# A change to a kernel

A Trainium2 kernel in Tile. Each change is traced through the code before it is run; then its result is given, and at the end why.

## The inputs

From the reference program:

~~~python
kernel_name = 'mk_flamingo_gated_d2_seqx_r4_493b93'
~~~

The reference program's inputs, by name, type and shape:

~~~text
x: float32 [4, 512, 512]
ctx_2048: float32 [4, 512, 512]
g_xattn: float32 [2]
g_ffn: float32 [2]
L0_xattn_wq: float32 [512, 512]
L0_xattn_bq: float32 [512]
L0_xattn_wkv: float32 [1024, 512]
L0_xattn_bkv: float32 [1024]
L0_xattn_wp: float32 [512, 512]
L0_xattn_bp: float32 [512]
L0_ffn_gate_w: float32 [512, 8]
L0_ffn_w1: float32 [8, 512, 448]
L0_ffn_w2: float32 [8, 448, 512]
L0_ffn_w3: float32 [8, 512, 448]
L0_ffn_sw1: float32 [512, 448]
L0_ffn_sw2: float32 [448, 512]
L0_ffn_sw3: float32 [512, 448]
L0_ffn_expert_bias: float32 [8]
L1_xattn_ln_w: float32 [512]
L1_xattn_ln_b: float32 [512]
L1_xattn_wq: float32 [2048, 512]
L1_xattn_wq_scale: float32 []
L1_xattn_q_in_scale: float32 [512]
L1_xattn_wqx: float32 [2048, 512]
L1_xattn_wqx_scale: float32 []
L1_xattn_qx_in_scale: float32 [512]
L1_xattn_wk: float32 [1024, 512]
L1_xattn_wk_scale: float32 []
L1_xattn_k_in_scale: float32 [512]
L1_xattn_wv: float32 [1024, 512]
L1_xattn_wv_scale: float32 []
L1_xattn_v_in_scale: float32 [512]
L1_xattn_w_kv_x: float32 [2048, 512]
L1_xattn_qln_w: float32 [128]
L1_xattn_qln_b: float32 [128]
L1_xattn_kln_w: float32 [128]
L1_xattn_kln_b: float32 [128]
L1_xattn_qxln_w: float32 [128]
L1_xattn_qxln_b: float32 [128]
L1_xattn_kxln_w: float32 [128]
L1_xattn_kxln_b: float32 [128]
L1_xattn_wproj: float32 [512, 4096]
L1_xattn_proj_w_scale: float32 []
L1_xattn_proj_in_scale: float32 []
L1_xattn_proj_smooth: float32 [4096]
L1_ffn_w_gate_up: float32 [2816, 512]
L1_ffn_w_down: float32 [512, 1408]
L1_ffn_norm_weight: float32 [512]
~~~

## The kernel

This version passes the check below. Parts that the changes do not touch are left out, as marked.

~~~python
import math
from contextlib import ExitStack
from functools import partial
import concourse.bass as bass
import concourse.tile as tile
from concourse import mybir
from concourse.bass import ts
from concourse.masks import make_identity
from concourse._compat import with_exitstack
F32 = mybir.dt.float32
BF = mybir.dt.bfloat16
F32R = mybir.dt.float32r
# ... lines 13 to 16 left out
AX = mybir.AxisListType
PSUM = bass.MemoryType.PSUM
P = 128
B, S, D = 4, 512, 512
T = B * S
NT = T // P
TB = S // P
KC = D // P
EPS = 1e-5
# ... lines 26 to 28 left out
E, HID, HC = 8, 448, 112
NHC = HID // HC
SLOTS = (2 * T + E * (P - 1)) // P
G, HPG, D1 = 8, 2, 128
FP8_MAX = 448.0
NP = G // 2
HP = 2 * HPG
F, FCH = 1408, 352
NF = F // P
_COLS = [
# ... lines 39 to 43 left out
_ROWS = [
# ... lines 45 to 48 left out
    out, at = {}, 0
# ... lines 50 to 53 left out
COLS, NCOLS = _offsets(_COLS)
ROWS, NROWS = _offsets(_ROWS)
class Kernel:
    def __init__(self, ctx, tc, a, out):
        self.tc, self.nc, self.a, self.out = tc, tc.nc, a, out
        self.flip = 0
        nc = self.nc
        const = ctx.enter_context(tc.tile_pool(name="const", bufs=1))
        self.const = const
        self.small = ctx.enter_context(tc.tile_pool(name="small", bufs=4))
        self.x = const.tile([P, NT, D], F32, name="x_res")
        xv = a["x"].rearrange("(n p) d -> p n d", p=P)
        self.pcol = const.tile([P, NCOLS], F32, name="pcol_sb")
        self.rows = const.tile([P, NROWS], F32, name="rows_sb")
        nc.sync.dma_start(self.pcol, a["pcol"])
        nc.sync.dma_start(self.rows, a["rows"].partition_broadcast(P))
        for b in range(B):
            nc.sync.dma_start(self.x[:, ts(b, TB), :], xv[:, ts(b, TB), :])
        self.ident = const.tile([P, P], F32, name="ident")
        make_identity(nc, self.ident)
        self.identb = const.tile([P, P], BF, name="identb")
        nc.vector.tensor_copy(self.identb, self.ident)
        self.ones = const.tile([P, P], F32, name="ones")
        nc.gpsimd.memset(self.ones, 1.0)
        self.neghalf = const.tile([P, 8], F32, name="neghalf")
        nc.gpsimd.memset(self.neghalf, -0.5)
        self.tg = const.tile([P, 4], F32, name="tg")
        nc.scalar.activation(self.tg, self.row("gates"), AF.Tanh)
    def col(self, name):
        lo, hi = COLS[name]
        return self.pcol[:, lo:hi]
    def row(self, name):
        lo, hi = ROWS[name]
        return self.rows[:, lo:hi]
# ... lines 88 to 102 left out
    def layernorm(self, pairs):
        nc, n = self.nc, len(pairs)
        mv = self.small.tile([P, n, 2], F32, tag="ln_mv")
        for i, (_, src) in enumerate(pairs):
            st = self.small.tile([P, 6], F32, tag="ln_st")
            nc.vector.bn_stats(st, src)
            nc.vector.bn_aggr(mv[:, i, :], st)
        rstd = self.small.tile([P, n], F32, tag="ln_rstd")
        self.rsqrt_eps(rstd, mv[:, :, 1], n)
        for i, (dst, src) in enumerate(pairs):
            nc.vector.tensor_scalar(
                dst, src, mv[:, i, 0:1], rstd[:, i : i + 1], ALU.subtract, ALU.mult
            )
    def int8_scales(self, s, r, amax):
        nc = self.nc
        nc.vector.tensor_scalar(s, amax, 1.0 / 127.0, 1e-8, ALU.mult, ALU.max)
        nc.vector.reciprocal(r, s)
    def absmax(self, out, src):
        self.nc.vector.tensor_reduce(out, src, AX.X, ALU.max, apply_absolute_value=True)
    def round_codes(self, out, src, r, tmp):
        nc = self.nc
        nc.vector.tensor_scalar(tmp, src, r, MAGIC, ALU.mult, ALU.add)
        nc.vector.tensor_scalar(out, tmp, -MAGIC, None, ALU.add)
    def round_e4m3(self, out, y, e, c, t):
        nc = self.nc
        nc.vector.tensor_scalar(e, y.bitcast(U16), 0x7F80, None, ALU.bitwise_and)
# ... lines 129 to 139 stand in the diff
    def later(self, ticks, step):
        self.due.setdefault(self.now + ticks, []).append(step)
    def fill(self, steps, every):
        self.steps, self.every = list(steps), every
    def tick(self):
        for step in self.due.pop(self.now, []):
            step()
        if self.steps and self.now % self.every == 0:
            self.steps.pop(0)()
        self.now += 1
    def fill_all(self):
        while self.steps:
            self.steps.pop(0)()
# ... lines 153 to 155 left out
def xattn_int8(k):
    nc, tc, a = k.nc, k.tc, k.a
    HG = KC
    with ExitStack() as ctx:
        wpool = ctx.enter_context(tc.tile_pool(name="a_w", bufs=1))
        p1 = ctx.enter_context(tc.tile_pool(name="a_1", bufs=1))
        p2 = ctx.enter_context(tc.tile_pool(name="a_2", bufs=2))
        p4 = ctx.enter_context(tc.tile_pool(name="a_4", bufs=4))
        p5 = ctx.enter_context(tc.tile_pool(name="a_5", bufs=5))
        p6 = ctx.enter_context(tc.tile_pool(name="a_6", bufs=6))
        dram = ctx.enter_context(
            tc.tile_pool(name="a_d", bufs=2, space=bass.MemoryType.DRAM)
        )
        ps_m = ctx.enter_context(tc.tile_pool(name="a_psm", bufs=2, space=PSUM))
        ps_s = ctx.enter_context(tc.tile_pool(name="a_pss", bufs=2, space=PSUM))
        ps_t = ctx.enter_context(tc.tile_pool(name="a_pst", bufs=2, space=PSUM))
        ps_o = ctx.enter_context(tc.tile_pool(name="a_pso", bufs=2, space=PSUM))
        scale = 1.0 / math.sqrt(DH0)
# ... lines 174 to 186 left out
        k.slots = tc.dram_tile([SLOTS * P, D], F32, name="slots_in")
# ... lines 188 to 191 left out
        def coded_weight(name):
            am = k.small.tile([P, KC], F32, tag="w_am")
            ws = []
# ... lines 195 to 202 left out
            codes = p1.tile([P, KC, D], BF, tag="a_xc", name=f"codes_{name}")
# ... lines 204 to 207 left out
                pt = ps_m.tile([P, D], BF, tag="ps_m", name=f"ptw_{name}{ic}")
# ... lines 209 to 212 left out
        wqT, sq = coded_weight("wq")
# ... lines 214 to 217 left out
        pb = ps_m.tile([P, D], F32, tag="ps_m", name="sp_rows")
# ... lines 219 to 237 left out
        def prepare(b):
            ctxT = ctxTs.pop(b)
# ... lines 240 to 244 left out
            def codes():
                xns = [
                    p6.tile([P, D], F32, tag="a_tmp", name=f"a_xn{b}_{t}") for t in range(TB)
                ]
                k.layernorm([(xn, k.x[:, b * TB + t, :]) for t, xn in enumerate(xns)])
                am = k.small.tile([P, TB], F32, tag="x_am")
                for t, xn in enumerate(xns):
                    k.absmax(am[:, t : t + 1], xn)
                rx = k.small.tile([P, TB], F32, tag="x_r")
                k.int8_scales(sx, rx, am)
                for t, xn in enumerate(xns):
                    k.round_codes(xc[:, t, :], xn, rx[:, t : t + 1], xn)
            def value(t):
                pv = ps_m.tile([P, D], F32, tag="ps_m")
# ... lines 259 to 265 left out
                pt = ps_m.tile([P, S], BF, tag="ps_m")
# ... lines 267 to 270 left out
                pb = ps_m.tile([P, S], F32, tag="ps_m")
# ... lines 272 to 282 left out
                pk = ps_m.tile([P, S], F32, tag="ps_m")
# ... lines 284 to 292 left out
                pq = ps_m.tile([P, S], F32, tag="ps_m")
# ... lines 294 to 304 left out
        def attend(line, b, oc, qk, of, batch):
# ... lines 306 to 326 left out
            def turn(h, qt):
                half = qt // 2
                if qt % 2 == 0:
                    got["pT", h, half] = p6.tile(
# ... lines 331 to 337 left out
            def weigh(half):
                pTs = [got.pop(("pT", h, half)) for h in range(4)]
                po = ps_o.tile([P, 2 * P], F32, tag="ps_o")
# ... lines 341 to 347 left out
            def codes(qt):
                pt = ps_m.tile([P, D], F32, tag="ps_m")
                for c in range(KC):
                    nc.tensor.transpose(pt[:, ts(c, P)], batch["oT", c][:, ts(qt, P)], k.ident)
                rs = k.small.tile([P, H0], F32, tag="a_rs")
                nc.vector.reciprocal(rs, sums[:, qt, :])
                o = p6.tile([P, D], F32, tag="a_tmp")
                nc.vector.tensor_tensor(
                    o.rearrange("p (h d) -> p h d", d=DH0),
                    pt.rearrange("p (h d) -> p h d", d=DH0),
                    rs[:, :, None].to_broadcast([P, H0, DH0]),
                    ALU.mult,
                )
                am = k.small.tile([P, 1], F32, tag="o_am")
                k.absmax(am, o)
                so = k.small.tile([P, 1], F32, tag="o_s")
                ro = k.small.tile([P, 1], F32, tag="o_r")
                k.int8_scales(so, ro, am)
                c8 = p2.tile([P, D], BF, tag="a_oc")
                k.round_codes(c8, o, ro, o)
                got["c8", qt] = c8, so
            def project(qt):
                c8, so = got.pop(("c8", qt))
                pt = ps_m.tile([P, D], BF, tag="ps_m")
# ... lines 372 to 375 left out
                pp = ps_m.tile([P, D], F32, tag="ps_m")
# ... lines 377 to 397 left out
        line = Line()
        of, steps = prepare(0)
        qk, more = heads(0, 0, of)
        for step in steps + more:
            step()
        for b in range(B):
            batch = {}
            for oc in range(HG):
                now, now_of = qk, of
                if oc + 1 < HG:
                    qk, steps = heads(b, oc + 1, of)
                elif b + 1 < B:
                    load_ctx(b + 1)
                    of, steps = prepare(b + 1)
                    qk, more = heads(b + 1, 0, of)
                    steps = steps + more
                else:
                    steps = []
                line.fill(steps, 1)
# ... lines 417 to 429 stand in the diff
        ps_o = ctx.enter_context(tc.tile_pool(name="m_pso", bufs=2, space=PSUM))
        rows_in = k.slots
        rows_out = tc.dram_tile([SLOTS * P, D], F32, name="slots_out")
        w13 = [p1.tile([P, KC, 2, HID], F32, name=f"m_w13_{j}") for j in range(2)]
        w2 = [p1.tile([HC, NHC, D], F32, name=f"m_w2_{j}") for j in range(2)]
        def load_shared():
            nc.sync.dma_start(w13[1], a["sw13"])
            nc.sync.dma_start(w2[1], a["sw2"])
        gw = p1.tile([P, KC, E], F32, name="gate_w")
        nc.sync.dma_start(gw, a["gate_w"].rearrange("(c p) e -> p c e", p=P))
        load_shared()
# ... lines 441 to 448 left out
        iota_s = iota([1, SLOTS], "iota_s", [[1, SLOTS]])
        before = p1.tile([P, P], F32, name="before")
        nc.gpsimd.affine_select(
            before, k.ones, pattern=[[1, P]], compare_op=ALU.is_gt, fill=0.0, base=0,
            channel_multiplier=-1,
        )
        csum = [p1.tile([P, 8 + NT, E], F32, name=f"csum{j}") for j in range(2)]
        esum = [p1.tile([P, 4 + E], F32, name=f"esum{j}") for j in range(2)]
        for j in range(2):
            nc.gpsimd.memset(csum[j], 0.0)
            nc.gpsimd.memset(esum[j], 0.0)
# ... lines 460 to 470 stand in the diff
                pt = ps_m.tile([P, S], F32, tag="ps_m")
                for t in range(TB):
                    nc.tensor.transpose(pt[:, ts(t, P)], xn[b][:, t, ts(c, P)], k.ident)
                k.evac(xT[b][:, c, :], pt)
            pg = ps_m.tile([P, TB, E], F32, tag="ps_m")
            for t in range(TB):
                for c in range(KC):
                    nc.tensor.matmul(
                        pg[:, t, :], lhsT=xT[b][:, c, ts(t, P)], rhs=gw[:, c, :],
                        start=(c == 0), stop=(c == KC - 1),
# ... lines 481 to 487 stand in the diff
                for half, pp in enumerate((pu, pw)):
                    for c in range(KC):
                        nc.tensor.matmul(
                            pp, lhsT=w13[1][:, c, half, ts(m, HC)], rhs=xT[b][:, c, :],
                            start=(c == 0), stop=(c == KC - 1),
                        )
                sl = p4.tile([P, S], F32, tag="m_row", name=f"m_sl{b}_{m}")
                nc.scalar.activation(sl[:HC], pu, AF.Silu)
                nc.vector.tensor_tensor(h[:, m, :], sl[:HC], pw, ALU.mult)
            for t in range(TB):
                po = ps_o.tile([P, D], F32, tag="ps_o")
                for m in range(NHC):
                    nc.tensor.matmul(
                        po, lhsT=h[:, m, ts(t, P)], rhs=w2[1][:, m, :],
                        start=(m == 0), stop=(m == NHC - 1),
# ... lines 503 to 510 stand in the diff
            return p1.tile([P, NT, E], F32, name=name)
        def by_token(name):
            return p1.tile([P, NT], F32, name=name)
        mx = by_token("r_mx")
        nc.vector.tensor_reduce(mx, lg, AX.X, ALU.max)
        sc = by_expert("r_sc")
        nc.vector.tensor_tensor(sc, lg, bc(mx), ALU.subtract)
        nc.scalar.activation(sc, sc, AF.Exp)
        sm = by_token("r_sm")
        nc.vector.tensor_reduce(sm, sc, AX.X, ALU.add)
        nc.vector.reciprocal(sm, sm)
        nc.vector.tensor_tensor(sc, sc, bc(sm), ALU.mult)
        sel = by_expert("r_sel")
        nc.vector.tensor_tensor(
            sel, sc, k.row("e_bias")[:, None, :].to_broadcast([P, NT, E]), ALU.add
        )
        iota_b = iota8[:, None, :].to_broadcast([P, NT, E])
        hots = []
        for r in range(2):
# ... lines 530 to 534 left out
            first = by_token(f"r_first{r}")
# ... lines 536 to 543 left out
        pt = ps_m.tile([P, 2, NT, E], F32, tag="ps_m", name="r_counts")
# ... lines 545 to 547 left out
        src = 0
# ... lines 549 to 562 left out
        src = 0
# ... lines 564 to 582 left out
        for r, hot in enumerate(hots):
# ... lines 584 to 586 left out
            nc.vector.tensor_reduce(pos, at, AX.X, ALU.add)
            posi = p1.tile([P, NT], I32, name=f"r_posi{r}")
            nc.vector.tensor_copy(posi, pos)
            where.append(posi)
            nc.vector.tensor_tensor(at, hot, sc, ALU.mult)
            s = by_token(f"r_s{r}")
            nc.vector.tensor_reduce(s, at, AX.X, ALU.add)
            score.append(s)
        def at_rows(of, r, n):
            return bass.IndirectOffsetOnAxis(ap=where[r][:, n : n + 1], axis=0)
        scatters = []
        for n in range(NT):
            for r in range(2):
                row = p4.tile([P, D], F32, tag="m_row", name=f"m_row{n}_{r}")
                nc.vector.tensor_scalar(
                    row, xn[n // TB][:, n % TB, :], score[r][:, n : n + 1], None, ALU.mult
                )
                scatters.append(
                    nc.gpsimd.indirect_dma_start(rows_in, at_rows(where, r, n), row, None).ins
# ... lines 606 to 611 stand in the diff
                owners[:, s : s + 1], engines=(mybir.EngineType.SP,), min_val=0, max_val=E - 1,
                skip_runtime_bounds_check_because="it is at most E - 1 by construction",
# ... lines 614 to 621 stand in the diff
                    mybir.DependencyInfo(mybir.DependencyClass.Sync, mybir.DependencyReason.DATA),
                    reason="any of them may write a row of the slot",
                )
            got["work", s] = work
        def load_down(s):
            nc.sync.dma_start(w2[s % 2], a["w2"][got["e", s]], cond=got["new", s])
        def turn_in(s):
            work = got["work", s]
            pt = ps_m.tile([P, KC, P], F32, tag="ps_m")
            for c in range(KC):
                nc.tensor.transpose(pt[:, c, :], work[:, 0, ts(c, P)], k.ident)
            k.evac(work[:, 1, :].rearrange("p (c t) -> p c t", c=KC), pt)
        def up(s):
            work, w = got["work", s], w13[s % 2]
            pu = ps_h.tile([P, HID], F32, tag="ps_h")
            pw = ps_h.tile([P, HID], F32, tag="ps_h")
            for c in range(KC):
                for half, pp in enumerate((pu, pw)):
                    nc.tensor.matmul(
                        pp, lhsT=work[:, 1, ts(c, P)], rhs=w[:, c, half, :],
                        start=(c == 0), stop=(c == KC - 1),
                    )
            nc.scalar.activation(work[:, 2, 0:HID], pu, AF.Silu)
            nc.vector.tensor_tensor(work[:, 2, 0:HID], work[:, 2, 0:HID], pw, ALU.mult)
        def turn_hidden(s):
            work = got["work", s]
            pt = ps_m.tile([P, NHC, P], F32, tag="ps_m")
            for m in range(NHC):
                nc.tensor.transpose(pt[:HC, m, :], work[:, 2, ts(m, HC)], k.ident)
            k.evac(work[:HC, 3, :].rearrange("p (c t) -> p c t", c=NHC), pt[:HC])
        def down(s):
            work, w = got.pop(("work", s)), w2[s % 2]
            po = ps_o.tile([P, D], F32, tag="ps_o")
            for m in range(NHC):
                nc.tensor.matmul(
                    po, lhsT=work[:HC, 3, ts(m, P)], rhs=w[:, m, :],
                    start=(m == 0), stop=(m == NHC - 1),
# ... lines 659 to 665 stand in the diff
        turn_in(0)
        up(0)
        turn_in(1)
        for s in range(SLOTS):
            if s + 1 < SLOTS:
                up(s + 1)
            turn_hidden(s)
            if s + 2 < SLOTS:
                load(s + 2)
                turn_in(s + 2)
# ... lines 676 to 711 stand in the diff
        nc.gpsimd.tensor_tensor(hl[:, 1, :], raw, hl[:, 0, :].bitcast(F32), ALU.subtract)
        nc.sync.dma_start(to, hl.bitcast(F32))
    def fetch(pool, of):
        raw = pool.tile([P, 512], F32, tag="s_raw")
        nc.sync.dma_start(raw, of)
        return raw
# ... lines 718 to 745 stand in the diff
        p2 = ctx.enter_context(tc.tile_pool(name="g_2", bufs=2))
        p3 = ctx.enter_context(tc.tile_pool(name="g_3", bufs=3))
        p4 = ctx.enter_context(tc.tile_pool(name="g_4", bufs=4))
        p5 = ctx.enter_context(tc.tile_pool(name="g_5", bufs=5))
        p6 = ctx.enter_context(tc.tile_pool(name="g_6", bufs=6))
        ps_p = ctx.enter_context(tc.tile_pool(name="g_psp", bufs=2, space=PSUM))
        ps_s = ctx.enter_context(tc.tile_pool(name="g_pss", bufs=2, space=PSUM))
# ... lines 753 to 763 stand in the diff
            ws2[name] = p1.tile([P, 1], F32, name=f"{name}2")
            nc.vector.tensor_tensor(ws2[name], ws[name], ws[name], ALU.mult)
            nc.vector.tensor_scalar(ws2[name], ws2[name], 1.0 / D1, None, ALU.mult)
# ... lines 767 to 801 stand in the diff
                w = p6.tile([P, 2, 512], F32R, tag="g_w", name=f"g_w{source}{tag}_{c}")
                nc.sync.dma_start(w.bitcast(F32), scratch[source][i, :, c])
                made.append(w)
# ... lines 805 to 822 stand in the diff
            kT = p2.tile([P, 2, S], F32, tag="g_kT", name=f"g_kT{tag}")
            v = p2.tile([P, TB, 2 * D1], F32, tag="g_v", name=f"g_v{tag}")
            got = {}
            def multiply_q(t):
                if t == 0:
                    got["q"] = load_w("qx" if src else "q", i, tag)
                pq = ps_p.tile([P, HP, D1], F32, tag="ps_p")
                for c in range(KC):
                    for half in range(2):
                        nc.tensor.matmul(
                            pq, lhsT=sources[1 if src else 0][:, c, ts(t, P)],
                            rhs=got["q"][c][:, half, :],
                            start=(c == 0 and half == 0), stop=(c == KC - 1 and half == 1),
                        )
                hn = p5.tile([P, HP, D1], F32, tag="g_tmp")
                normalised(pq, HP, "wqx_s" if src else "wq_s", hn)
                got["hq", t] = hn
            def turn_q(t):
                hn = got.pop(("hq", t))
                pt = ps_t.tile([P, HP, P], F32, tag="ps_t")
                for h in range(HP):
                    nc.tensor.transpose(pt[:, h, :], hn[:, h, :], k.ident)
                n = "qxln" if src else "qln"
                nc.scalar.activation(
                    qT[:, :, ts(t, P)], pt, AF.Identity,
                    scale=k.col(f"{n}_w"), bias=k.col(f"{n}_b"),
# ... lines 849 to 898 stand in the diff
            got, codes = {}, []
            wp = []
            for h in range(HP):
                w = p4.tile([P, 2, 512], F32R, tag="g_wp", name=f"g_wp{b}_{i}_{src}_{h}")
                nc.sync.dma_start(w.bitcast(F32), scratch["proj"][i, src, h])
                wp.append(w)
            def scores(n, h, qt):
                pss = ps_s.tile([P, S], F32, tag="ps_s")
                nc.tensor.matmul(
                    pss, lhsT=qT[:, h, ts(qt, P)], rhs=kT[:, h // HPG, :], start=True, stop=True
                )
                nm = k.small.tile([P, 1], F32, tag="nm")
                nc.vector.tensor_reduce(nm, pss, AX.X, ALU.max, negate=True)
                p = p3.tile([P, S], F32, tag="g_p")
                sm = k.small.tile([P, 1], F32, tag="g_sm")
                nc.scalar.activation(p, pss, AF.Exp, bias=nm, accum_out=sm)
                rs = k.small.tile([P, 1], F32, tag="g_rs")
                nc.vector.reciprocal(rs, sm)
                nc.gpsimd.tensor_scalar(p, p, rs, 1.0, ALU.mult, ALU.mult)
                got[n] = p
            def turn(n, h, qt):
                if qt == 0:
                    got["pT"] = p3.tile([P, TB, S], F32, tag="g_pT", name=f"g_pT{b}_{i}_{src}_{h}")
                p = got.pop(n)
                pt = ps_t.tile([P, TB, P], F32, tag="ps_t")
                for c in range(TB):
                    nc.tensor.transpose(pt[:, c, :], p[:, ts(c, P)], k.ident)
                k.evac(got["pT"][:, :, ts(qt, P)], pt)
                if qt == TB - 1:
                    got["full", h] = got.pop("pT")
            def weigh(h):
                pT = got.pop(("full", h))
                po = ps_o.tile([P, S], F32, tag="ps_o")
                for c in range(TB):
                    nc.tensor.matmul(
                        po, lhsT=v[:, c, ts(h // HPG, D1)], rhs=pT[:, c, :],
                        start=(c == 0), stop=(c == TB - 1),
# ... lines 936 to 942 stand in the diff
                for h, cq in enumerate(codes):
                    for half in range(2):
                        nc.tensor.matmul(
                            po, lhsT=cq[:, ts(t, P)], rhs=wp[h][:, half, :],
                            start=(h == 0 and half == 0), stop=(h == HP - 1 and half == 1),
                        )
                xt = k.x[:, b * TB + t, :]
                nc.vector.scalar_tensor_tensor(xt, po, gain, xt, ALU.mult, ALU.add)
            units = [(h, qt) for h in range(HP) for qt in range(TB)]
            for n, (h, qt) in enumerate(units):
                line.later(2, partial(turn, n, h, qt))
                if qt == TB - 1:
                    line.later(3, partial(weigh, h))
                if n == len(units) - 1:
                    for t in range(TB):
                        line.later(6 + t, partial(project_out, t))
# ... lines 959 to 967 stand in the diff
            now, steps = qkv, []
            if n + 1 < len(units):
                nb, ni, nsrc = units[n + 1]
                if nb != b:
                    sources, steps = tokens(nb)
                qkv, more = project_in(nb, ni, nsrc, sources)
                steps = steps + more
            line.fill(steps, 1)
# ... lines 976 to 989 stand in the diff
    out = k.out.rearrange("(n p) d -> p n d", p=P)
    with ExitStack() as ctx:
        p1 = ctx.enter_context(tc.tile_pool(name="f_1", bufs=1))
        p2 = ctx.enter_context(tc.tile_pool(name="f_2", bufs=2))
        ps_t = ctx.enter_context(tc.tile_pool(name="f_pst", bufs=2, space=PSUM))
        ps_g = ctx.enter_context(tc.tile_pool(name="f_psg", bufs=4, space=PSUM))
        ps_o = ctx.enter_context(tc.tile_pool(name="f_pso", bufs=2, space=PSUM))
        norm_w = k.spread(p1, "norm_w")
        def ternary(name, n, cols):
            codes = p1.tile([P, n, cols], BF, name=f"codes_{name}")
            inv = p1.tile([P, 1], F32, name=f"inv_{name}")
            part = p1.tile([P, n], F32, name=f"part_{name}")
            raws = []
            for i in range(n):
                w = p1.tile([P, cols], F32, tag=f"raw_{name}{i}", name=f"raw_{name}{i}")
                nc.sync.dma_start(w, a[name][:, i, :])
                nc.vector.tensor_reduce(
                    part[:, i : i + 1], w, AX.X, ALU.add, apply_absolute_value=True
                )
                raws.append(w)
# ... lines 1010 to 1041 left out
        def enter(n):
            xt = k.x[:, n, :]
            xn = p2.tile([P, D], F32, tag="t_xn")
# ... lines 1045 to 1060 left out
        def widen(xcT, dq):
            hid = p2.tile([P, F], F32, tag="t_hid")
            for j in range(F // FCH):
                pg = ps_g.tile([P, FCH], F32, tag="ps_g")
                pu = ps_g.tile([P, FCH], F32, tag="ps_g")
                for ps, c0 in ((pg, j * FCH), (pu, F + j * FCH)):
                    for c in range(KC):
                        nc.tensor.matmul(
                            ps, lhsT=xcT[:, ts(c, P)], rhs=wg[:, c, c0 : c0 + FCH],
# ... lines 1070 to 1080 left out
        def leave(n, hc, dq2):
# ... lines 1082 to 1088 left out
            po = ps_o.tile([P, D], F32, tag="ps_o")
            for f in range(NF):
                nc.tensor.matmul(
                    po, lhsT=hcT[:, f, :], rhs=wd[:, f, :],
                    start=(f == 0), stop=(f == NF - 1),
                )
            y = p2.tile([P, D], F32, tag="t_y")
            nc.vector.scalar_tensor_tensor(y, po, dq2, xt, ALU.mult, ALU.add)
            nc.sync.dma_start(out[:, n, :], y)
        coded, hidden = enter(0), None
        for n in range(NT):
            now, before = coded, hidden
            if n + 1 < NT:
                coded = enter(n + 1)
            hidden = widen(*now)
            if before is not None:
                leave(n - 1, *before)
        leave(NT - 1, *hidden)
@with_exitstack
def kernel_body(ctx: ExitStack, tc: tile.TileContext, a: dict, out: bass.AP):
# ... lines 1109 to 1116 stand in the diff
    i = {name: np.asarray(v) for name, v in inputs.items()}
    x1, xf = "L1_xattn_", "L1_ffn_"
    def cols(v, n):
        return v.reshape(n, P).T
    where = {
        "bq": (i["L0_xattn_bq"], 4), "bk": (i["L0_xattn_bkv"][:D], 4),
        "ln_w": (i[x1 + "ln_w"], 4), "ln_b": (i[x1 + "ln_b"], 4),
        "q_in": (i[x1 + "q_in_scale"], 4), "qx_in": (i[x1 + "qx_in_scale"], 4),
        "k_in": (i[x1 + "k_in_scale"], 4), "v_in": (i[x1 + "v_in_scale"], 4),
        "smooth": (i[x1 + "proj_smooth"], 32),
    }
    for h in ("q", "qx", "k", "kx"):
        for s in ("w", "b"):
            where[f"{h}ln_{s}"] = (i[f"{x1}{h}ln_{s}"], 1)
    pcol = np.concatenate([cols(*where[name]) for name, _ in _COLS], axis=1)
    row = {
        "e_bias": i["L0_ffn_expert_bias"],
        "gates": np.concatenate([i["g_xattn"], i["g_ffn"]]),
        "wq_s": i[x1 + "wq_scale"], "wqx_s": i[x1 + "wqx_scale"], "wk_s": i[x1 + "wk_scale"],
        "wv_s": i[x1 + "wv_scale"], "pw_s": i[x1 + "proj_w_scale"],
        "pin_s": i[x1 + "proj_in_scale"],
    }
    rows = np.concatenate([row[name].reshape(-1) for name, _ in _ROWS])
# ... lines 1140 to 1147 left out
    w_kvx = np.concatenate([lin(wkvx[: G * D1]), lin(wkvx[G * D1 :])], axis=3)
# ... lines 1149 to 1182 left out
~~~

## The check

Each version is built for the chip and then run in the instruction-level simulator with its race detector on. The run must end, and the outputs must be finite and agree with the reference within bounds. A version can fail by a data race, a semaphore race, a deadlock, NaN or inf, wrong values, a read of memory that it has not written, or a refusal by the build. The simulator fills memory that was never written with NaN and refuses most reads of bytes that still belong to an earlier tile. Tile gives a tile its slot at its first write; tiles of one tag take their slots in the order in which the code first writes them, while other ready work may be reordered; a deadlock over slots is found when the kernel is built.

## Change 1, to the kernel above

~~~diff
--- before.py
+++ after.py
@@ -129,11 +129,56 @@
         nc.vector.tensor_scalar(c, e.bitcast(BF), 2.0**-6, 1.5 * 2.0**20, ALU.max, ALU.mult)
         nc.gpsimd.tensor_tensor(t, y, c, ALU.add)
         nc.gpsimd.tensor_tensor(out, t, c, ALU.subtract)
+    def normalised(self, hn, ps, heads, sq, ws=None, ws2=None):
+        nc = self.nc
+        nc.scalar.activation(sq, ps, AF.Square)
+        ss = self.small.tile([P, heads], F32, tag="g_ss")
+        nc.vector.tensor_reduce(ss, sq, AX.X, ALU.add)
+        nc.vector.tensor_scalar(ss, ss, ws2 or 1.0 / D1, EPS, ALU.mult, ALU.add)
+        rstd = self.small.tile([P, heads], F32, tag="g_rstd")
+        nc.gpsimd.tensor_tensor(rstd, ss, self.neghalf[:, :heads], ALU.pow)
+        if ws is not None:
+            nc.vector.tensor_scalar(rstd, rstd, ws, None, ALU.mult)
+        nc.vector.tensor_tensor(
+            hn, ps, rstd[:, :, None].to_broadcast([P, heads, D1]), ALU.mult
+        )
     def row_of(self, ps, vec):
         nc = self.nc
         diag = self.small.tile([P, P], F32, tag="diag")
         nc.gpsimd.tensor_scalar(diag, self.ident, vec, 1.0, ALU.mult, ALU.mult)
         nc.tensor.matmul(ps, lhsT=self.ones, rhs=diag, start=True, stop=True)
+class Codes:
+    def __init__(self, k, pool):
+        nc = k.nc
+        self.k, self.pool = k, pool
+        lo, hi = COLS["q_in"][0], COLS["smooth"][1]
+        self.rin = pool.tile([P, hi - lo], F32, name="r_in")
+        nc.vector.reciprocal(self.rin, k.pcol[:, lo:hi])
+    def place(self, i, dtype, name):
+        return self.pool.tile([P, KC, S], dtype, tag=f"g_xq{i}", name=name)
+    def tokens(self, b, new_xn, new_tmp, new_ps, pool):
+        k, nc = self.k, self.k.nc
+        xq = [self.place(i, F32R, f"g_xq{i}_{b}") for i in range(4)]
+        got = {}
+        def norm():
+            xn = new_xn(b)
+            k.layernorm([(xn[:, t, :], k.x[:, b * TB + t, :]) for t in range(TB)])
+            k.layernorm([(xn[:, t, :], xn[:, t, :]) for t in range(TB)])
+            got["xn"] = xn
+        def codes(c):
+            xn = got["xn"]
+            pt = new_ps()
+            for t in range(TB):
+                nc.tensor.transpose(pt[:, ts(t, P)], xn[:, t, ts(c, P)], k.ident)
+            lnT = new_tmp()
+            nc.vector.tensor_scalar(
+                lnT, pt, k.col("ln_w")[:, c : c + 1], k.col("ln_b")[:, c : c + 1],
+                ALU.mult, ALU.add,
+            )
+            for i in range(4):
+                j = i * KC + c
+                fp8_codes(k, pool, new_tmp(), xq[i][:, c, :], lnT, self.rin[:, j : j + 1])
+        return xq, [norm] + [partial(codes, c) for c in range(KC)]
 class Line:
     def __init__(self):
         self.now, self.due, self.steps, self.every = 0, {}, [], 1
@@ -417,13 +462,13 @@
                 attend(line, b, oc, now, now_of, batch)
                 line.fill_all()
         line.drain()
-def moe(k, split):
+def moe(k, split, codes8, scratch):
     nc, tc, a = k.nc, k.tc, k.a
     with ExitStack() as ctx:
         p1 = ctx.enter_context(tc.tile_pool(name="m_1", bufs=1))
         p2 = ctx.enter_context(tc.tile_pool(name="m_2", bufs=2))
-        p4 = ctx.enter_context(tc.tile_pool(name="m_4", bufs=4))
-        p7 = ctx.enter_context(tc.tile_pool(name="m_7", bufs=7))
+        p4 = ctx.enter_context(tc.tile_pool(name="m_4", bufs=5))
+        p6 = ctx.enter_context(tc.tile_pool(name="m_6", bufs=6))
         ps = ctx.enter_context(tc.tile_pool(name="m_s", bufs=2))
         ps_m = ctx.enter_context(tc.tile_pool(name="m_psm", bufs=2, space=PSUM))
         ps_h = ctx.enter_context(tc.tile_pool(name="m_psh", bufs=4, space=PSUM))
@@ -460,11 +505,8 @@
         xT, xn = [], []
         lg = p1.tile([P, NT, E], F32, name="logits")
         for b in range(B):
-            xn.append(p7.tile([P, TB, D], F32, tag="m_big", name=f"m_xn{b}"))
-            if b < 2:
-                xT.append(p7.tile([P, KC, S], F32, tag="m_big", name=f"m_xT{b}"))
-            else:
-                xT.append(p1.tile([P, KC, S], F32, name=f"m_xT{b}"))
+            xn.append(p6.tile([P, TB, D], F32, tag="m_big", name=f"m_xn{b}"))
+            xT.append(codes8.place(b, F32, f"m_xT{b}"))
         for b in range(B):
             k.layernorm([(xn[b][:, t, :], k.x[:, b * TB + t, :]) for t in range(TB)])
             for c in range(KC):
@@ -481,7 +523,7 @@
                     )
             k.evac(lg[:, ts(b, TB), :], pg)
         def shared(b):
-            h = p7.tile([HC, NHC, S], F32, tag="m_big", name=f"m_h{b}")
+            h = p6.tile([HC, NHC, S], F32, tag="m_big", name=f"m_h{b}")
             for m in range(NHC):
                 pu = ps_h.tile([HC, S], F32, tag="ps_h")
                 pw = ps_h.tile([HC, S], F32, tag="ps_h")
@@ -503,8 +545,6 @@
                     )
                 xt = k.x[:, b * TB + t, :]
                 nc.vector.scalar_tensor_tensor(xt, po, k.tg[:, 2:3], xt, ALU.mult, ALU.add)
-        shared(0)
-        shared(1)
         def bc(col):
             return col[:, :, None].to_broadcast([P, NT, E])
         def by_expert(name):
@@ -606,6 +646,8 @@
                 )
                 tc.declare_no_dep(scatters[-1], group="scatter", reason="rows are distinct")
                 tc.add_to_no_dep_group("scatter", scatters[-1])
+        for b in range(B):
+            shared(b)
         got = {}
         def load(s):
             e = got["e", s] = nc.values_load(
@@ -614,8 +656,9 @@
             )
             got["new", s] = None if s < 2 else e != got["e", s - 2]
             nc.sync.dma_start(w13[s % 2], a["w13"][e], cond=got["new", s])
-            work = p7.tile([P, 4, D], F32, tag="m_big", name=f"m_work{s}")
-            rows = nc.sync.dma_start(work[:, 0, :], rows_in[ts(s, P), :])
+        def load_rows(s):
+            work = p6.tile([P, 4, D], F32, tag="m_big", name=f"m_work{s}")
+            rows = nc.scalar.dma_start(work[:, 0, :], rows_in[ts(s, P), :])
             for scatter in scatters:
                 tc.add_manual_dep(
                     rows.ins, scatter.name,
@@ -659,7 +702,9 @@
                 )
             y = p4.tile([P, D], F32, tag="m_row", name=f"m_y{s}")
             nc.scalar.activation(y, po, AF.Copy, scale=k.tg[:, 2:3])
-            nc.sync.dma_start(rows_out[ts(s, P), :], y)
+            nc.scalar.dma_start(rows_out[ts(s, P), :], y)
+        for s in range(4):
+            load_rows(s)
         for s in range(2):
             load(s)
             load_down(s)
@@ -676,36 +721,91 @@
             down(s)
             if s + 2 < SLOTS:
                 load_down(s + 2)
+            if s + 4 < SLOTS:
+                load_rows(s + 4)
             for _ in range(-(-len(split) // (SLOTS - s))):
                 split.pop(0)(ps)
-        load_shared()
-        shared(2)
-        shared(3)
-        for n in range(NT):
+        ctxT = []
+        for b in range(B):
+            ctxT.append(p6.tile([P, KC, S], F32, tag="m_big", name=f"m_ctxT{b}"))
+            nc.sync.dma_start(
+                ctxT[b], a["ctxT"][:, ts(b, S)].rearrange("(c p) t -> p c t", p=P)
+            )
+        kaff = p1.tile([P, 2], F32, name="kx_affine")
+        for j, name in enumerate(("kxln_w", "kxln_b")):
+            nc.vector.tensor_scalar(
+                kaff[:, j : j + 1], k.col(name), 1.0 / math.sqrt(D1), None, ALU.mult
+            )
+        def fetch(n):
             for r in range(2):
                 y = p4.tile([P, D], F32, tag="m_row", name=f"m_got{n}_{r}")
                 nc.gpsimd.indirect_dma_start(y, None, rows_out, at_rows(where, r, n))
                 xt = k.x[:, n, :]
                 nc.vector.tensor_tensor(xt, xt, y, ALU.add)
+        def context(i):
+            w = p6.tile([P, KC, 512], F32, tag="m_big", name=f"m_wx{i}")
+            nc.sync.dma_start(w, a["w_kvx"][i])
+            for c in range(KC):
+                centred(k, w[:, c, 0:256], 2)
+            for b in range(B):
+                for t in range(TB):
+                    pk = ps_h.tile([P, 2 * 2, D1], F32, tag="ps_h")
+                    for c in range(KC):
+                        nc.tensor.matmul(
+                            pk, lhsT=ctxT[b][:, c, ts(t, P)], rhs=w[:, c, :],
+                            start=(c == 0), stop=(c == KC - 1),
+                        )
+                    hn = p4.tile([P, 2, 2, D1], F32, tag="m_row", name=f"m_hn{i}_{b}_{t}")
+                    k.normalised(hn[:, 0], pk[:, 0:2, :], 2, hn[:, 1])
+                    kv = p4.tile([P, 2, 2, D1], F32, tag="m_row", name=f"m_kv{i}_{b}_{t}")
+                    nc.scalar.copy(kv[:, 1], pk[:, 2:4, :])
+                    pt = ps_m.tile([P, 2, P], F32, tag="ps_m")
+                    for h in range(2):
+                        nc.tensor.transpose(pt[:, h, :], hn[:, 0, h, :], k.ident)
+                    nc.vector.tensor_scalar(
+                        kv[:, 0], pt, kaff[:, 0:1], kaff[:, 1:2], ALU.mult, ALU.add
+                    )
+                    nc.sync.dma_start(scratch["kx"][b, i, t], kv)
+                yield
+        def new_xn(b):
+            return p6.tile([P, TB, D], F32, tag="m_big", name=f"g_xn{b}")
+        def new_tmp():
+            return p4.tile([P, S], F32, tag="m_row", name="m_tmp")
+        def new_ps():
+            return ps_m.tile([P, S], F32, tag="ps_m", name="m_ps")
+        for n in range(TB):
+            fetch(n)
+        first, steps = codes8.tokens(0, new_xn, new_tmp, new_ps, p2)
+        rest = list(range(TB, NT))
+        n = 0
+        for i in range(NP):
+            for _ in context(i):
+                n += 1
+                if n >= 3 and steps:
+                    steps.pop(0)()
+                elif rest:
+                    for _ in range(2):
+                        if rest:
+                            fetch(rest.pop(0))
+        return first
+def centred(k, w, heads):
+    nc = k.nc
+    wv = w.rearrange("p (h d) -> p h d", d=D1)
+    m = k.small.tile([P, heads], F32, tag="s_mean")
+    nc.vector.tensor_reduce(m, wv, AX.X, ALU.add)
+    nc.vector.tensor_scalar(m, m, -1.0 / D1, None, ALU.mult)
+    nc.vector.tensor_tensor(wv, wv, m[:, :, None].to_broadcast([P, heads, D1]), ALU.add)
 def split_weights(k):
     nc, tc, a = k.nc, k.tc, k.a
     s = {
         "q": tc.dram_tile([NP, P, KC, 2, 512], F32, name="s_q"),
         "qx": tc.dram_tile([NP, P, KC, 2, 512], F32, name="s_qx"),
         "kv": tc.dram_tile([NP, P, KC, 2, 512], F32, name="s_kv"),
-        "kvx": tc.dram_tile([NP, P, KC, 512], F32, name="s_kvx"),
+        "kx": tc.dram_tile([B, NP, TB, P, 2, 2, D1], F32, name="s_kx"),
         "proj": tc.dram_tile([NP, 2, HP, P, 2, 512], F32, name="s_proj"),
     }
     def scaled(out, raw, name, c):
         nc.vector.tensor_scalar(out, raw, k.col(name)[:, c : c + 1], None, ALU.mult)
-    def centred(pool, w, heads):
-        wv = w.rearrange("p (h d) -> p h d", d=D1)
-        m = k.small.tile([P, heads], F32, tag="s_mean")
-        nc.vector.tensor_reduce(m, wv, AX.X, ALU.add)
-        nc.vector.tensor_scalar(m, m, -1.0 / D1, None, ALU.mult)
-        nc.vector.tensor_tensor(
-            wv, wv, m[:, :, None].to_broadcast([P, heads, D1]), ALU.add
-        )
     def halves(pool, raw, to):
         hl = pool.tile([P, 2, 512], F32R, tag="s_hl")
         nc.scalar.copy(hl[:, 0, :], raw)
@@ -718,28 +818,24 @@
     def query(name, i, c, pool):
         raw = fetch(pool, a[f"w_{name}"][i, :, c, :])
         scaled(raw, raw, f"{name}_in", c)
-        centred(pool, raw, HP)
+        centred(k, raw, HP)
         halves(pool, raw, s[name][i, :, c])
     def key_value(i, c, pool):
         raw = fetch(pool, a["w_kv"][i, :, c, :])
         scaled(raw[:, 0:256], raw[:, 0:256], "k_in", c)
         scaled(raw[:, 256:512], raw[:, 256:512], "v_in", c)
-        centred(pool, raw[:, 0:256], 2)
+        centred(k, raw[:, 0:256], 2)
         halves(pool, raw, s["kv"][i, :, c])
-    def key_value_x(i, c, pool):
-        raw = fetch(pool, a["w_kvx"][i, :, c, :])
-        centred(pool, raw[:, 0:256], 2)
-        nc.sync.dma_start(s["kvx"][i, :, c], raw)
     def project(i, src, h, pool):
         halves(pool, fetch(pool, a["w_proj"][i, src, h]), s["proj"][i, src, h])
     steps = []
     for i in range(NP):
         for name in ("q", "qx"):
             steps += [partial(query, name, i, c) for c in range(KC)]
-        steps += [partial(f, i, c) for f in (key_value, key_value_x) for c in range(KC)]
+        steps += [partial(key_value, i, c) for c in range(KC)]
         steps += [partial(project, i, src, h) for src in range(2) for h in range(HP)]
     return s, steps
-def xattn_fp8(k, scratch):
+def xattn_fp8(k, scratch, codes8, sources):
     nc, tc, a = k.nc, k.tc, k.a
     with ExitStack() as ctx:
         p1 = ctx.enter_context(tc.tile_pool(name="g_1", bufs=1))
@@ -753,11 +849,7 @@
         ps_t = ctx.enter_context(tc.tile_pool(name="g_pst", bufs=2, space=PSUM))
         ps_o = ctx.enter_context(tc.tile_pool(name="g_pso", bufs=2, space=PSUM))
         scale = 1.0 / math.sqrt(D1)
-        lo, hi = COLS["q_in"][0], COLS["smooth"][1]
-        rin = p1.tile([P, hi - lo], F32, name="r_in")
-        nc.vector.reciprocal(rin, k.pcol[:, lo:hi])
-        one = p1.tile([P, 1], F32, name="g_one")
-        nc.vector.memset(one, 1.0)
+        rin = codes8.rin
         ws, ws2 = {}, {}
         for name in ("wq_s", "wqx_s", "wk_s"):
             ws[name] = k.row(name)
@@ -767,35 +859,17 @@
         gain = p1.tile([P, 1], F32, name="out_gain")
         nc.vector.tensor_tensor(gain, k.row("pin_s"), k.row("pw_s"), ALU.mult)
         nc.vector.tensor_tensor(gain, gain, k.tg[:, 1:2], ALU.mult)
-        kaff = p1.tile([P, 4], F32, name="k_affine")
-        for i, name in enumerate(("kln_w", "kln_b", "kxln_w", "kxln_b")):
+        kaff = p1.tile([P, 2], F32, name="k_affine")
+        for i, name in enumerate(("kln_w", "kln_b")):
             nc.vector.tensor_scalar(kaff[:, i : i + 1], k.col(name), scale, None, ALU.mult)
+        def new_xn(b):
+            return p3.tile([P, TB, D], F32, tag="g_pT", name=f"g_xn{b}")
+        def new_tmp():
+            return p5.tile([P, S], F32, tag="g_tmp", name="g_tmp")
+        def new_ps():
+            return ps_p.tile([P, S], F32, tag="ps_p", name="g_ps")
         def tokens(b):
-            ctxT = p1.tile([P, KC, S], F32, tag="g_ctxT", name=f"g_ctxT{b}")
-            nc.sync.dma_start(ctxT, a["ctxT"][:, ts(b, S)].rearrange("(c p) t -> p c t", p=P))
-            xq = [
-                p1.tile([P, KC, S], F32R, tag=f"g_xq{i}", name=f"g_xq{i}_{b}") for i in range(4)
-            ]
-            got = {}
-            def norm():
-                xn = p3.tile([P, TB, D], F32, tag="g_pT", name=f"g_xn{b}")
-                k.layernorm([(xn[:, t, :], k.x[:, b * TB + t, :]) for t in range(TB)])
-                k.layernorm([(xn[:, t, :], xn[:, t, :]) for t in range(TB)])
-                got["xn"] = xn
-            def codes(c):
-                xn = got["xn"]
-                pt = ps_p.tile([P, S], F32, tag="ps_p")
-                for t in range(TB):
-                    nc.tensor.transpose(pt[:, ts(t, P)], xn[:, t, ts(c, P)], k.ident)
-                lnT = p5.tile([P, S], F32, tag="g_tmp")
-                nc.vector.tensor_scalar(
-                    lnT, pt, k.col("ln_w")[:, c : c + 1], k.col("ln_b")[:, c : c + 1],
-                    ALU.mult, ALU.add,
-                )
-                for i in range(4):
-                    j = i * KC + c
-                    fp8_codes(k, p2, p5, xq[i][:, c, :], lnT, rin[:, j : j + 1])
-            return (*xq, ctxT), [norm] + [partial(codes, c) for c in range(KC)]
+            return codes8.tokens(b, new_xn, new_tmp, new_ps, p2)
         def load_w(source, i, tag):
             made = []
             for c in range(KC):
@@ -805,18 +879,7 @@
             return made
         def normalised(ps, heads, w_scale, hn):
             sq = p5.tile([P, heads, D1], F32, tag="g_tmp")
-            nc.scalar.activation(sq, ps, AF.Square)
-            ss = k.small.tile([P, heads], F32, tag="g_ss")
-            nc.vector.tensor_reduce(ss, sq, AX.X, ALU.add)
-            mul = ws2[w_scale] if w_scale else 1.0 / D1
-            nc.vector.tensor_scalar(ss, ss, mul, EPS, ALU.mult, ALU.add)
-            rstd = k.small.tile([P, heads], F32, tag="g_rstd")
-            nc.gpsimd.tensor_tensor(rstd, ss, k.neghalf[:, :heads], ALU.pow)
-            if w_scale:
-                nc.vector.tensor_scalar(rstd, rstd, ws[w_scale], None, ALU.mult)
-            nc.vector.tensor_tensor(
-                hn, ps, rstd[:, :, None].to_broadcast([P, heads, D1]), ALU.mult
-            )
+            k.normalised(hn, ps, heads, sq, ws[w_scale], ws2[w_scale])
         def project_in(b, i, src, sources):
             tag = f"{b}_{i}_{src}"
             qT = p2.tile([P, HP, S], F32, tag="g_qT", name=f"g_qT{tag}")
@@ -849,50 +912,43 @@
                 )
             def multiply_kv(t):
                 pk = ps_p.tile([P, 2 * 2, D1], F32, tag="ps_p")
-                if src:
-                    if t == 0:
-                        got["kv"] = []
-                        for half in range(2):
-                            w = p6.tile([P, 2, 512], F32, tag="g_w", name=f"g_wx{tag}_{half}")
-                            nc.sync.dma_start(w, scratch["kvx"][i, :, ts(half, 2)])
-                            got["kv"] += [w[:, 0, :], w[:, 1, :]]
+                if t == 0:
+                    got["kv"] = load_w("kv", i, tag)
+                for half, of in ((0, 2), (1, 3)):
                     for c in range(KC):
-                        nc.tensor.matmul(
-                            pk, lhsT=sources[4][:, c, ts(t, P)], rhs=got["kv"][c],
-                            start=(c == 0), stop=(c == KC - 1),
-                        )
-                else:
-                    if t == 0:
-                        got["kv"] = load_w("kv", i, tag)
-                    for half, of in ((0, 2), (1, 3)):
-                        for c in range(KC):
-                            for part in range(2):
-                                nc.tensor.matmul(
-                                    pk[:, ts(half, 2), :], lhsT=sources[of][:, c, ts(t, P)],
-                                    rhs=got["kv"][c][:, part, ts(half, 256)],
-                                    start=(c == 0 and part == 0),
-                                    stop=(c == KC - 1 and part == 1),
-                                )
+                        for part in range(2):
+                            nc.tensor.matmul(
+                                pk[:, ts(half, 2), :], lhsT=sources[of][:, c, ts(t, P)],
+                                rhs=got["kv"][c][:, part, ts(half, 256)],
+                                start=(c == 0 and part == 0),
+                                stop=(c == KC - 1 and part == 1),
+                            )
                 hn = p5.tile([P, 2, D1], F32, tag="g_tmp")
-                normalised(pk[:, 0:2, :], 2, None if src else "wk_s", hn)
+                normalised(pk[:, 0:2, :], 2, "wk_s", hn)
                 got["hk", t] = hn
                 vt = v[:, t, :].rearrange("p (h d) -> p h d", d=D1)
-                if src:
-                    nc.scalar.copy(vt, pk[:, 2:4, :])
-                else:
-                    nc.scalar.activation(vt, pk[:, 2:4, :], AF.Copy, scale=k.row("wv_s"))
+                nc.scalar.activation(vt, pk[:, 2:4, :], AF.Copy, scale=k.row("wv_s"))
             def turn_k(t):
                 hn = got.pop(("hk", t))
                 pt = ps_t.tile([P, 2, P], F32, tag="ps_t")
                 for h in range(2):
                     nc.tensor.transpose(pt[:, h, :], hn[:, h, :], k.ident)
-                j = 2 if src else 0
                 nc.vector.tensor_scalar(
-                    kT[:, :, ts(t, P)], pt, kaff[:, j : j + 1], kaff[:, j + 1 : j + 2],
-                    ALU.mult, ALU.add,
+                    kT[:, :, ts(t, P)], pt, kaff[:, 0:1], kaff[:, 1:2], ALU.mult, ALU.add
                 )
             steps = [partial(f, t) for t in range(TB) for f in (multiply_q, turn_q)]
-            steps += [partial(f, t) for t in range(TB) for f in (multiply_kv, turn_k)]
+            if src:
+                kv = scratch["kx"][b, i]
+                for h in range(2):
+                    nc.sync.dma_start(
+                        kT[:, h, :].rearrange("p (t s) -> p t s", t=TB),
+                        kv[:, :, 0, h].rearrange("t p s -> p t s"),
+                    )
+                nc.sync.dma_start(
+                    v, kv[:, :, 1].rearrange("t p h d -> p t (h d)")
+                )
+            else:
+                steps += [partial(f, t) for t in range(TB) for f in (multiply_kv, turn_k)]
             return (qT, kT, v), steps
         def attend(line, b, i, src, qkv):
             qT, kT, v = qkv
@@ -936,7 +992,7 @@
                     )
                 cq = p5.tile([P, S], F32R, tag="g_cq", name=f"g_cq{b}_{i}_{src}{h}")
                 j = 4 * KC + src * G * HPG + i * HP + h
-                fp8_codes(k, p2, p5, cq, po, rin[:, j : j + 1])
+                fp8_codes(k, p2, new_tmp(), cq, po, rin[:, j : j + 1])
                 codes.append(cq)
             def project_out(t):
                 po = ps_o.tile([P, D], F32, tag="ps_o")
@@ -959,9 +1015,8 @@
                 scores(n, h, qt)
                 line.tick()
         line = Line()
-        sources, steps = tokens(0)
-        qkv, more = project_in(0, 0, 0, sources)
-        for step in steps + more:
+        qkv, steps = project_in(0, 0, 0, sources)
+        for step in steps:
             step()
         units = [(b, i, src) for b in range(B) for i in range(NP) for src in range(2)]
         for n, (b, i, src) in enumerate(units):
@@ -976,14 +1031,13 @@
             attend(line, b, i, src, now)
             line.fill_all()
         line.drain()
-def fp8_codes(k, pool, pool_t, out, src, r):
+def fp8_codes(k, pool, t, out, src, r):
     nc = k.nc
     y = pool.tile([P, S], BF, tag="f_y")
     nc.vector.tensor_scalar(y, src, r, FP8_MAX, ALU.mult, ALU.min)
     nc.vector.tensor_scalar(y, y, -FP8_MAX, None, ALU.max)
     e = pool.tile([P, S], U16, tag="f_e")
     c = pool.tile([P, S], BF, tag="f_c")
-    t = pool_t.tile([P, S], F32, tag="g_tmp")
     k.round_e4m3(out, y, e, c, t)
 def ffn_ternary(k):
     nc, tc, a = k.nc, k.tc, k.a
@@ -1109,8 +1163,10 @@
     k = Kernel(ctx, tc, a, out)
     xattn_int8(k)
     scratch, split = split_weights(k)
-    moe(k, split)
-    xattn_fp8(k, scratch)
+    with tc.tile_pool(name="codes", bufs=1) as pool:
+        codes8 = Codes(k, pool)
+        first = moe(k, split, codes8, scratch)
+        xattn_fp8(k, scratch, codes8, first)
     ffn_ternary(k)
 def _arrays(inputs):
     import numpy as np
~~~

### Trace

1. Inventory in diff order.
- `Kernel.normalised` is new. It takes `sq`, `ws`, `ws2` and uses small tags `g_ss` and `g_rstd`.
- `Codes` is new. It holds `rin`, and `place` makes `[P, KC, S]` tiles under tags `g_xq0..3`.
- `moe` has `m_row` at 5 slots and `m_big` at 6. `xT` moves to `g_xq{b}`, and all four `shared(b)` calls follow the scatters.
- `load` is split from `load_rows`, and rows and `y` move to the scalar queue.
- After the experts, `moe` adds `ctxT`, `kaff`, `context(i)` and interleaved `fetch` and token steps.
- `centred` becomes global. Scratch `kvx` gives way to `kx`.
- `xattn_fp8` reads cross K and V from `kx` by DMA. `fp8_codes` takes `t`.
- `kernel_body` opens the pool `codes` around both stages.

2. Are the shared weights intact when `shared(0..3)` runs? `load_shared()` fills `w13[1]` and `w2[1]` early. `load(1)` and `load_down(1)` overwrite them later in code, so ordinary WAR dependencies hold them. For s = 0 and 1, `got["new", s]` is None, so both copies load unconditionally. The scatters read `xn`, not `k.x`, so adding the shared result to `k.x` later changes nothing there.

3. `m_big`, six slots of 8 KiB. `xn0..3` take four and h0 and h1 take the rest. h2 and h3 need releases, and the scatters' `row` reads of `xn` precede them in code. `load_rows(0..3)` follows. In the loop, s=0 reads works 0, 1 and 2, then `down(0)` ends work 0 and `load_rows(4)` writes. At s=34, `load_rows(38)` is the last one, since SLOTS = (4096+1016)//128 = 39. At most four works plus a releasing one are alive. `turn_in(s + 2)` always finds its entry, because `load_rows(s+2)` ran at s-2 or in the prologue.

4. Do the row loads still wait for the scatters? The `rows.ins` loop with `DependencyClass.Sync` stays in `load_rows`, so moving the DMA from SP to ACT keeps every edge. `rows_out` is written from ACT and gathered by gpsimd. It is a tracked DRAM tile, so the queue does not matter.

5. `m_big` after the experts: four `ctxT` tiles stay live to the last context. wx0 is the fifth. `yield` stands inside `for b`, so each context gives four trips, sixteen in all. Trips 1 and 2 fetch 4..7. Trips 3..7 run norm and four codes. Norm writes `g_xn0`, the sixth. Trip 5 comes after wx1 is first written, with `g_xn0` still live. wx1 must take wx0's slot, whose last reader was trip 4. Would a strictly rotating slot need `ctxT0` instead? In the passing version h1 was the eighth tile of seven slots while `xn0` was still wanted by the scatters. Rotation would have stopped that build, so slots come from whatever is free. No cycle exists here.

6. Fetch coverage: 0..3 come first, 4..7 at trips 1 and 2, and 8..15 at trips 8..11. All sixteen are fetched once. Norm for batch 0 needs only tiles 0..3, which are already added.

7. `m_row`, five slots of 2 KiB. Each context tile writes `hn` and then `kv`. `[P,2,2,128]` F32 is 2048 bytes. The codes step keeps `lnT` while four `t` tiles come in turn. Live need is two or three, so there is no deadlock.

8. `g_xq` has one buffer per tag. `m_xT{b}` is last read in `shared(b)`. `g_xq{i}_0` is first written at trip 4, and batch 1's set is written in the last unit of batch 0. That unit's own Q steps have all run before its `attend`, so the old set has no later reader.

9. PSUM: `pk` is one bank, and pools of 2, 4 and 2 give eight banks. `pk` is read by ACT (Square, copy) and DVE. Same-bank pairs on different engines are the `PSUM_COLLISION` case of the Trainium skill's PSUM page, but these are accesses to one tile, which the framework serialises. GPSIMD touches only `ss` and `neghalf`, in SBUF.

10. Layout of `kx`. `kv[:, 0]` is `[d, h, token]` after the transpose with `kaff`, whose scale is 1/sqrt(D1) as before. `kv[:, 1]` is `[token, h, d]`. The store covers `[b, i, t]` for every b, i and t. The read `kv[:, :, 0, h]` is `[t, p, s]`, reordered to `p t s` into `kT[:, h, :]`. V reads `[t, p, h, d]` into `p t (h d)`, matching `ts(h // HPG, D1)`. All bytes are written. Both steps keep partitions in dim 0 on the SBUF side.

11. Early DMA into `v`. `project_in(n+1)` now writes `v` before `attend(n)`. With two buffers, `v(n+1)` wants the slot of `v(n-1)`, whose last `weigh` is due three ticks into unit n's numbering. In code, `multiply_q(0)` of n+1 comes first on PE, and its `load_w` sits behind the `v` DMA on SP. In strict code order that closes a ring: SP waits for weigh, PE waits for the q weights, and weigh is behind them.

12. Does the schedule keep strict order? `wp` has four buffers and four tiles per unit. In the passing version `wp(n)` is requested at the head of `attend(n)` on SP, while `project_out` of n-1 reads `wp(n-1)` at ticks 6..9 later. The `g_w` loads come after those requests in code, the same ring. That build passes because a first write without a slot is not ready and ready work goes ahead. For `v`, the data graph has no edge from weigh(n-1) to v(n+1), and same-tag order adds none. `kT(n-1)` is last read by scores that are already emitted.

13. Scalars: in `ws2 or 1.0 / D1`, `ws2` is a tile or None, so an ordinary object gives truth. A tile refusing truth testing would stop the build, and no printed line shows that. `ws` uses `is not None`. `wk_s`, `wq_s` and `wqx_s` all exist in both dicts. `sources[of]` with 2 and 3 indexes a list of four. `p7` has no remaining printed user; lines 441 to 448 are not shown.

14. Space in `moe`, in KiB: x and constants about 35, small about 5, codes 32, expert weights 44, `m_big` 48, `m_row` 10, split pool 12, fp8 temporaries 6. That is about 192, plus router tiles of several KiB. The limit is about 208 and unseen tiles prevent an exact sum. Growth is about 16. In `xattn_fp8` the total falls by `ctxT`.

15. Weighing: no certain fault was found. The remaining risks are space in `moe` and the truth test. The riskiest new access is the early DMA into `v`. It is closed by the `wp` request pattern in `attend`, which already relies on ready work overtaking. The forecast is a pass.

Verdict before the run: it passes the check (chance of passing: 80 in 100).

### Result

The version passed the check. It also gave the right result on a Trainium2 chip.

## Why change 1 passed

A near version deadlocked:

~~~text
DeadlockException: Deadlock detected!
Tile m_kv1_0_9184 (needed by I-9198, InstTensorCopy from kernel.py::763) is waiting for a slot of tag 'm_big' of pool 'm_6' (bufs=6); all of that tag's slots are held by g_xn0_9002, m_ctxT0_8667, m_ctxT1_8669, m_ctxT2_8671, m_ctxT3_8673, m_wx1_9166.
Tile pt_9235 (needed by I-9236, InstMatmult from kernel.py::766) is waiting for a slot of tag 'ps_m' of pool 'm_psm' (bufs=2); all of that tag's slots are held by pt_9199, pt_9217.
Tile pk_9306 (needed by I-9307, InstMatmult from kernel.py::757) is waiting for a slot of tag 'ps_h' of pool 'm_psh' (bufs=4); all of that tag's slots are held by pk_9185, pk_9203, pk_9221, pk_9239.
[cut]
~~~

From that version to this one (the hunks that bear on the fault; 2 others are left out):

~~~diff
--- before.py
+++ after.py
@@ -468,5 +468,5 @@
         p1 = ctx.enter_context(tc.tile_pool(name="m_1", bufs=1))
         p2 = ctx.enter_context(tc.tile_pool(name="m_2", bufs=2))
-        p4 = ctx.enter_context(tc.tile_pool(name="m_4", bufs=4))
+        p4 = ctx.enter_context(tc.tile_pool(name="m_4", bufs=5))
         p6 = ctx.enter_context(tc.tile_pool(name="m_6", bufs=6))
         ps = ctx.enter_context(tc.tile_pool(name="m_s", bufs=2))
@@ -749,7 +749,4 @@
                 centred(k, w[:, c, 0:256], 2)
             for b in range(B):
-                kv = p6.tile([P, 2, 2 * S], F32, tag="m_big", name=f"m_kv{i}_{b}")
-                kT = kv[:, 0, :].rearrange("p (h s) -> p h s", h=2)
-                v = kv[:, 1, :].rearrange("p (t d) -> p t d", t=TB)
                 for t in range(TB):
                     pk = ps_h.tile([P, 2 * 2, D1], F32, tag="ps_h")
@@ -761,12 +758,13 @@
                     hn = p4.tile([P, 2, 2, D1], F32, tag="m_row", name=f"m_hn{i}_{b}_{t}")
                     k.normalised(hn[:, 0], pk[:, 0:2, :], 2, hn[:, 1])
-                    nc.scalar.copy(v[:, t, :].rearrange("p (h d) -> p h d", d=D1), pk[:, 2:4, :])
+                    kv = p4.tile([P, 2, 2, D1], F32, tag="m_row", name=f"m_kv{i}_{b}_{t}")
+                    nc.scalar.copy(kv[:, 1], pk[:, 2:4, :])
                     pt = ps_m.tile([P, 2, P], F32, tag="ps_m")
                     for h in range(2):
                         nc.tensor.transpose(pt[:, h, :], hn[:, 0, h, :], k.ident)
                     nc.vector.tensor_scalar(
-                        kT[:, :, ts(t, P)], pt, kaff[:, 0:1], kaff[:, 1:2], ALU.mult, ALU.add
+                        kv[:, 0], pt, kaff[:, 0:1], kaff[:, 1:2], ALU.mult, ALU.add
                     )
-                nc.sync.dma_start(scratch["kx"][b, i], kv)
+                    nc.sync.dma_start(scratch["kx"][b, i, t], kv)
                 yield
         def new_xn(b):
~~~

The tight place is tag `m_big`, with six slots, while the context projections overlap batch 0's token steps. Four `m_ctxT` tiles live until the last context and one `m_wx{i}` is in use. `g_xn0` lives from the norm at trip 3 to `codes(3)` at trip 7. That makes six.

The near version put a seventh there: `kv = p6.tile([P, 2, 2 * S], F32, tag="m_big", ...)`. Its message lists exactly `g_xn0`, the four `m_ctxT` and `m_wx1` as holders, with `m_kv1_0` waiting. The ring is likely this. The evacuations into `m_kv1_0` cannot run, so `pt_9199` and `pt_9217` keep both `ps_m` slots. `codes(1)` to `codes(3)` need a `ps_m` tile through `new_ps()`, so `g_xn0` is never released. The waiting `pk` tile is a link too: its four `ps_h` holders also wait for those evacuations, so the later matmuls that read `m_wx1` cannot run and `m_wx1` is not released either.

Here `kv` is a `[P, 2, 2, D1]` tile per `t` under `m_row`, 2 KiB, stored at once by its own DMA. That keeps `m_big` at six. `wx1` reuses the slot of `wx0`, whose last reader is batch 3's matmuls. `m_row` now serves `hn`, `kv`, the gathered `y` and the token temporaries from `bufs=5`. Whether four would suffice is not run.

The deciding rule, that live tiles of a tag must fit its slots, comes from the message and the code.

The trace in hindsight. The forecast was right. Step 5 decided it: it counted four `ctxT`, one `wx` and `g_xn0` as six, and let `wx1` follow `wx0`. Step 7 covered `m_row`, the tag that now takes `kv`.

Step 9 is false in "GPSIMD touches only `ss` and `neghalf`": the `ALU.pow` line also writes `rstd`, still in SBUF.

Step 5's claim that rotation "would have stopped that build" was an unproved inference. The message's "all of that tag's slots are held by" supports its free-slot reading.

The result settles the space sum of step 14, the truth test of step 13, and the early `v` DMA of steps 11 and 12. Steps 13 and 14 rested on a guess and on left-out lines; step 12 inferred the builder's behaviour. Step 15 named the `v` DMA as riskiest, while `m_big` had no spare slot.

To carry over. When stages are interleaved through a generator over one pool tag, count every tile live at one time, across each yield and between two yields, against `bufs`. Then check whether the steps that would release the longest-lived tile need a PSUM slot held by work waiting on that same tag.
